# A change to a kernel

A Trainium2 kernel in raw Bass. Each change is traced through the code before it is run; then its result is given, and at the end why.

## The inputs

The reference program's inputs, by name, type and shape:

~~~text
x: float32 [4, 512, 512]
fside_BxS2xS2_0: float32 [4, 512, 512]
ctx_1024: float32 [4, 512, 256]
L0_attn_q_weight: float32 [512, 512]
L0_attn_k_weight: float32 [512, 512]
L0_attn_v_weight: float32 [512, 512]
L0_attn_o_weight: float32 [512, 512]
L0_attn_q_bias: float32 [512]
L0_attn_k_bias: float32 [512]
L0_attn_v_bias: float32 [512]
L0_attn_o_bias: float32 [512]
L0_ffn_router_w: float32 [8, 512]
L0_ffn_w1: float32 [2048, 512]
L0_ffn_b1: float32 [2048]
L0_ffn_w2: float32 [512, 2048]
L0_ffn_b2: float32 [512]
~~~

## The kernel

This version passes the check below. Parts that the changes do not touch are left out, as marked.

~~~python
from contextlib import ExitStack
import concourse.bass as bass
from concourse import mybir
F32, BF16, U32, I32 = mybir.dt.float32, mybir.dt.bfloat16, mybir.dt.uint32, mybir.dt.int32
ALU, ACT, AX = mybir.AluOpType, mybir.ActivationFunctionType, mybir.AxisListType
RMAX = bass.bass_isa.ReduceOp.max
RABS = bass.bass_isa.ReduceOp.absmax
P = 128
B, S, D = 4, 512, 512
T = B * S
NT = T // P
CT = D // P
HEADS, DH = 32, 16
CHUNK = 64
NC = T // CHUNK
GH = 4
NG = HEADS // GH
NI = B * NG
# ... lines 19 to 24 stand in the diff
ST = SLOTS // P
FT = FF // P
FFH = D // 2
EPS = 1e-6
Q8 = 127.0
RING = 4
MROW = 96
Q_PARTS = (0, 0, 0, 1, 1, 2)
K_PARTS = (0, 1, 2, 0, 1, 0)
class Own:
    def __init__(self, eng, sem):
        self.eng, self.sem, self.n = eng, sem, 0
    def __call__(self, ins):
        self.n += 1
        ins.then_inc(self.sem, 1)
        self.eng.wait_ge(self.sem, self.n)
def decoder_kernel(nc, x, fside, ctxw, wq, wk, wv, wo, bq, bk, bv, bo, router, w1, b1, w2, b2, out, stop="all"):
    ctx = ExitStack()
    with ctx:
        def sb(name, shape, dt=F32):
            return ctx.enter_context(nc.sbuf_tensor(name, shape, dt))
        def sem(name):
            return ctx.enter_context(nc.semaphore(name))
        def dram(name, shape, dt=F32):
            return nc.dram_tensor(name, shape, dt, kind="Internal").ap()
        slab = [sb(f"slab{i}", [P, 8192]) for i in range(5)]
        X = slab[0][:, :].rearrange("p (t d) -> p t d", d=D)
        HT = slab[1][:, :].rearrange("p (b c t) -> p b c t", b=B, c=CT)
        QT = slab[2][:, 0:4096].bitcast(BF16).rearrange("p (b c t) -> p b c t", b=B, c=CT)
        QTF = slab[2][:, 0:4096].bitcast(BF16)
        XF = [slab[2][:, 4096:6144], slab[2][:, 6144:8192], slab[1][:, 6144:8192]]
        SPLIT = slab[1][:, 0:6144].bitcast(BF16).rearrange("p (r s t) -> p r s t", r=2, s=3)
# ... lines 57 to 60 left out
        V = slab[4][:, :].rearrange("p (b g k c) -> p b g k c", b=B, g=NG, k=KB)
        CBB = slab[3][:, :].rearrange("p (t d) -> p t d", d=D)
        QP = slab[2][:, 0:4096].bitcast(BF16).rearrange("p (r h q) -> p r h q", r=RING, h=GH)
        KP = slab[2][:, 4096:8192].bitcast(BF16).rearrange("p (r h q) -> p r h q", r=RING, h=GH)
        PROB = slab[3][:, :].rearrange("p (k h q) -> p k h q", k=KB, h=GH)
        CTX = slab[1][:, :].rearrange("p (g q) -> p g q", q=S)
        H2 = slab[1][:, :].rearrange("p (t d) -> p t d", d=D)
        DIN = (D, FFH)
        def tiles(n, lo, width, dt=F32):
            a = slab[n][:, lo:lo + (width * 4 if dt == F32 else width * 2)]
            a = a if dt == F32 else a.bitcast(dt)
            return a.rearrange("p (t d) -> p t d", t=4)
        def turned(n, lo, w):
            return slab[n][:, lo:lo + w * 2].bitcast(BF16).rearrange("p (i t) -> p i t", i=w // P)
        LSTEPS = 2 * B
# ... lines 76 to 100 left out
        XG = slab[2][:, 0:4096].rearrange("p (t d) -> p t d", d=D)
        XGT = slab[2][:, 4096:8192].rearrange("p (c t) -> p c t", c=CT)
        HID = [slab[n][:, :].rearrange("p (j t) -> p j t", t=S) for n in range(2)]
# ... lines 104 to 106 left out
        HB = sb("HB", [P, 4, D])
        SWV, SWO = sb("SWV", [P, D]), sb("SWO", [P, D])
        identf, ones = sb("identf", [P, P]), sb("ones", [P, P])
        identb = sb("identb", [P, P], BF16)
        CXS = HB[:, 0:2]
        VST = HB[:, 2:4].rearrange("p r (k h c) -> p r k h c", k=KB, h=GH)
        stats = sb("stats", [P, NT, 6])
        mv = sb("mv", [P, NT, 2])
        ve, rstd, half = sb("ve", [P, NT]), sb("rstd", [P, NT]), sb("half", [P, NT])
# ... lines 116 to 132 left out
        def route(*shape, dt=F32):
            n = 1
            for d in shape:
                n *= d
            words = n if dt != BF16 else n // 2
            a = wbf[:, at[0]:at[0] + words]
            at[0] += words
            if dt != F32:
                a = a.bitcast(dt)
            names = "abcd"[:len(shape)]
# ... lines 143 to 149 stand in the diff
        idxf = route(2, NT)
        iota8 = route(E, dt=F32)
        OH = route(2 * NT, E)
        OHB = route(2 * NT, E, dt=BF16)
        CUMA, CUMB, TOT = route(2 * NT, E), route(2 * NT, E), route(2 * NT, E)
        cnt, keep = route(2 * NT), route(2 * NT)
        wgt, anyk = route(NT), route(NT)
# ... lines 157 to 166 stand in the diff
        YR = WOT[:, 1:3]
        PS = ctx.enter_context(nc.psum_tensor("PS", [P, 8, 512], F32))
# ... lines 169 to 175 stand in the diff
        def bc(ap):
            return ap.unsqueeze(2).broadcast_to([P, ap.shape[1], CHUNK])
        def by_chunk(ap):
# ... lines 179 to 185 stand in the diff
        x_in = [sem(f"x_in{b}") for b in range(B)]
        w_in = [sem(f"w_in{m}") for m in range(4)]
        b_in, bcol_in = sem("b_in"), sem("bcol_in")
        dve_own, pool_own, act_own = sem("dve_own"), sem("pool_own"), sem("act_own")
        consts = sem("consts")
        sw_ready, w_scaled, wi_ready, wb_tr, wo_tr, wb_out, wo_out = (
            sem(n) for n in ("sw_ready", "w_scaled", "wi_ready", "wb_tr", "wo_tr", "wb_out", "wo_out"))
        ve_ready, rstd_ready, rows_ready, rows_tr, rows_out = (
            sem(n) for n in ("ve_ready", "rstd_ready", "rows_ready", "rows_tr", "rows_out"))
        tm_ready, tmax_ready, qs_ready, q_dve, q_act, q_step, q_pool = (
            sem(n) for n in ("tm_ready", "tmax_ready", "qs_ready", "q_dve", "q_act", "q_step", "q_pool"))
        cbt_ready, dg_ready, swrow_ready, swrow_out, cb_ready, ab_ready, cbrow_ready, cvd_out, cbb_in = (
            sem(n) for n in ("cbt_ready", "dg_ready", "swrow_ready", "swrow_out", "cb_ready", "ab_ready", "cbrow_ready", "cvd_out",
                             "cbb_in"))
        qk_mm, qk_scaled, qk_added, qk_h, qk_r, qk_m, qk_l = (
            sem(n) for n in ("qk_mm", "qk_scaled", "qk_added", "qk_h", "qk_r", "qk_m", "qk_l"))
        split_out = sem("split_out")
        v_mm, v_scaled, v_added = sem("v_mm"), sem("v_scaled"), sem("v_added")
        at_ready = sem("at_ready")
        qk_in = [sem(f"qk_in{r}") for r in range(RING)]
        s_ready, s_free, ms_ready, mt_ready, mt_copied = (
            sem(n) for n in ("s_ready", "s_free", "ms_ready", "mt_ready", "mt_copied"))
        mrow_in = [sem("mrow_in0"), sem("mrow_in1")]
        st_ready, probs, vst_ready, pv_done, cx_copied = (
            sem(n) for n in ("st_ready", "probs", "vst_ready", "pv_done", "cx_copied"))
        cx_out = [sem("cx_out0"), sem("cx_out1")]
        den_in, rd_ready, rb_mm = (sem(n) for n in ("den_in", "rd_ready", "rb_mm"))
        norm_done = sem("norm_done")
        bo_in, o_mm, o_scaled, o_added, x1_done = (sem(n) for n in ("bo_in", "o_mm", "o_scaled", "o_added", "x1_done"))
        lw_in = [sem(f"lw_in{n}") for n in range(4)]
        l_max, l_maxt, l_ratio, l_root, l_diag, l_row, l_xs, l_scale, l_scaled, l_xq, l_wq, l_qt, l_rowt, l_out = (
            sem("l_" + n) for n in ("max", "maxt", "ratio", "root", "diag", "row", "xs", "scale", "scaled", "xq", "wq", "qt",
                                    "rowt", "out"))
# ... lines 219 to 229 stand in the diff
            for i in range(RING):
                body(i, i, True)
            with eng.Fori(1, NI // RING - 1) as n:
                for r in range(RING):
                    body(n * RING + r, r, True)
            for i in range(NI - RING, NI):
                body(i, i % RING, i + 1 < NI)
        ORDER = [(0, 0), (1, 0), (0, 1), (1, 1), (2, 0), (2, 1), (3, 0), (3, 1)]
        DONE = {k: ORDER.index((k, 1)) for k in range(KB)}
        LEAD = [[("S", 1 + (2 * s + 4 + e) // 16, (2 * s + 4 + e) % 16) for e in range(2)]
# ... lines 240 to 248 left out
        def turns(i, lo=0, hi=len(TURN)):
            for n in range(lo, hi):
# ... lines 251 to 258 left out
        def _(sp):
# ... lines 260 to 271 left out
            for b in range(B):
                sp.dma_start(X[:, 4 * b:4 * b + 4], x[b].rearrange("(t p) d -> p t d", p=P)).then_inc(x_in[b], 16)
# ... lines 274 to 280 left out
            sp.wait_ge(cvd_out, 16)
            sp.wait_ge(cb_ready, 3)
            for u in range(2):
                sp.dma_start(CBB[64 * u:64 * u + 64],
                             CVD[0].rearrange("(t u) d -> u t d", u=2)[u:u + 1].broadcast_to([64, NT, D])).then_inc(cbb_in, 16)
            for k in range(8):
                m, o = k // 4, k % 4
                sp.wait_ge(qk_l, k + 1)
                for s in range(3):
                    sp.dma_start(QKS[m][s].rearrange("(b g) r q -> (g r) b q", b=B)[P * o:P * o + P],
                                 SPLIT[:, k % 2, s].rearrange("p (b q) -> p b q", b=B)).then_inc(split_out, 16)
            sp.wait_ge(v_mm, NT)
            sp.wait_ge(split_out, 16 * 24)
            def load_qk(i, r):
                row = 0
                for count in (3, 2, 1):
                    for m, dst in enumerate((QP, KP)):
                        part = Q_PARTS[row // DH]
                        src = QKS[m][part:part + 1] if m == 0 else QKS[m][0:count]
                        src = src[:, bass.ds(i, 1)].rearrange("s a (j h) q -> (s a) j (h q)", h=GH)
                        if m == 0:
                            src = src.broadcast_to([count, DH, GH * S])
                        sp.dma_start(dst[row:row + DH * count, r].rearrange("p h q -> p (h q)"),
                                     src).then_inc(qk_in[r], 16)
                    row += DH * count
            for i in range(3):
                load_qk(i, i)
            def body(i, r, more):
# ... lines 309 to 312 left out
                g = (i - r % 2) // 2 if isinstance(i, int) else (i - r % 2) * S
                for h in range(GH):
                    p0 = 64 * (r % 2) + DH * h
                    dst = CTX[p0:p0 + DH, g] if isinstance(i, int) else slab[1][p0:p0 + DH, bass.ds((i - r % 2) * (S // 2), S)]
# ... lines 317 to 321 left out
            sp.dma_start(HB[:, 0], DEN).then_inc(den_in, 16)
# ... lines 323 to 335 left out
            sp.dma_start(RWRAW[0:E], router).then_inc(rw_in, 16)
            sp.dma_start(b1col[:, :], b1.rearrange("(j p) -> p j", p=P), allow_slow_non_contiguous=True).then_inc(b12_in, 16)
            sp.dma_start(b2row, b2.unsqueeze(0).broadcast_to([P, D])).then_inc(b12_in, 16)
            sp.wait_ge(x2_done, 3)
            sp.dma_start(WRAW1, w1.rearrange("(j p) d -> p j d", p=P)).then_inc(w1_in, 16)
            for k, b in enumerate((0, 2, 1, 3)):
                sp.wait_ge(x2_done, k + 1)
                sp.dma_start(out[b].rearrange("(t p) d -> p t d", p=P), X[:, 4 * b:4 * b + 4]).then_inc(x2_out, 16)
            sp.wait_ge(sid_ready, 1)
            sp.dma_start(METAD.rearrange("(t p) k -> p t k", p=P), SMETA).then_inc(meta_init, 16)
            sp.wait_ge(wt_tr, 16)
            sp.dma_start(WRAW2, w2.rearrange("(o p) f -> p o f", p=P)).then_inc(w2_in, 16)
            sp.wait_ge(meta_out, 16 * NT)
            sp.dma_start(SMETA, METAD.rearrange("(t p) k -> p t k", p=P)).then_inc(meta_in, 16)
            sp.wait_ge(y_out, 16 * ST)
            if stop == "ctx":
                sp.wait_ge(norm_done, 16)
                for b in range(B):
                    sp.dma_start(out[b].rearrange("(c p) q -> p c q", p=P), CTX[:, 4 * b:4 * b + 4]).then_inc(dump, 16)
                sp.wait_ge(dump, 64)
        @block.gpsimd
        def _(pool):
            own = Own(pool, pool_own)
            own(nc.gpsimd.memset(identf[:, :], 0.0))
            nc.gpsimd.affine_select(out=identf[:, :], in_=identf[:, :], compare_op=ALU.not_equal, fill=1.0, base=0,
                                    pattern=[[-1, P]], channel_multiplier=1).then_inc(consts, 1)
            own(nc.gpsimd.memset(half[:, :], -0.5))
# ... lines 363 to 371 stand in the diff
                pool.wait_ge(qs_ready, k)
                lo = Q_DVE + Q_ACT
                flat, v = quantised(lo, BCN)
                rounding = rnd[:, 0:1].broadcast_to([P, flat.shape[1]])
                own(nc.gpsimd.tensor_tensor(v, v, bc(small["cbias"][:, lo:]), ALU.subtract))
                own(nc.gpsimd.tensor_tensor(v, v, bc(small["inv"][:, lo:]), ALU.mult))
                own(nc.gpsimd.tensor_tensor(flat, flat, rounding, ALU.add))
                own(nc.gpsimd.tensor_tensor(flat, flat, rounding, ALU.subtract))
                nc.gpsimd.tensor_tensor(by_chunk(QTF[:, CHUNK * lo:]), v, bc(small["pws"][:, lo:]),
                                        ALU.mult).then_inc(q_pool, 1)
            inv_std(1)
# ... lines 383 to 389 left out
            def third(k):
                pool.wait_ge(qk_m, k + 1)
                nc.gpsimd.tensor_tensor(SPLIT[:, k % 2, 2], XF[k % 3], SPLIT[:, k % 2, 1],
                                        ALU.subtract).then_inc(qk_l, 1)
            pool.wait_ge(cbb_in, 32)
            for t in range(NT):
# ... lines 396 to 398 left out
                nc.gpsimd.tensor_tensor(V[:, t // KB, :, t % KB], HB[:, t % 4].rearrange("p (g c) -> p g c", g=NG),
                                        CBB[:, t].rearrange("p (g c) -> p g c", g=NG), ALU.add).then_inc(v_added, 1)
# ... lines 401 to 403 left out
            def body(i, r, more):
                wait(pool, pv_done, KB * (i - 1))
                src = slab[4][:, bass.ds(i * (KB * 64), KB * 64)].rearrange("p (k h j) -> p k h j", k=KB, h=GH)
                for k in range(KB):
# ... lines 408 to 411 left out
            nc.gpsimd.tensor_copy(SPREAD.rearrange("p (r j) -> p r j", j=DH),
                                  identf[:, :].unsqueeze(2).broadcast_to([P, P, DH])).then_inc(consts, 1)
            quantise(2)
            pool.wait_ge(cbb_in, 64)
            for t in range(NT):
                pool.wait_ge(o_scaled, t + 1)
                nc.gpsimd.tensor_tensor(HB[:, t % 4], HB[:, t % 4], CBB[:, t], ALU.add).then_inc(o_added, 1)
            inv_std(2)
            own(nc.gpsimd.memset(ls[:, :], 0.5))
            def root(n):
                w = width(n) // P
                pool.wait_ge(l_ratio, n + 1)
                nc.gpsimd.tensor_tensor(lsi[:, 0:w], lr[:, 0:w], ls[:, 0:w], ALU.pow).then_inc(l_root, 1)
            for n in range(LSTEPS):
                root(n)
            inv_std(3)
            own(nc.gpsimd.memset(tri[:, :], 1.0))
            own(nc.gpsimd.affine_select(out=tri[:, :], in_=tri[:, :], compare_op=ALU.is_ge, fill=0.0, base=0,
                                        pattern=[[1, P]], channel_multiplier=-1))
# ... lines 431 to 437 stand in the diff
            nc.gpsimd.tensor_copy(iota8, dest[:, 0:E]).then_inc(sid_ready, 1)
            pool.wait_ge(dest_ready, 1)
            pool.wait_ge(meta_init, 16)
            for t in range(NT):
                nc.gpsimd.indirect_dma_start(METAD, bass.IndirectOffsetOnAxis(dest[:, t:t + 1], 0), META[:, t], None,
                                             bounds_check=SLOTS - 1, oob_is_err=False).then_inc(meta_out, 16)
            pool.wait_ge(wt_tr, 32)
            nc.gpsimd.memset(XG, 0.0).then_inc(xg_zero, 1)
            pool.wait_ge(xg_zero, 1)
            pool.wait_ge(sid_ready, 3)
            pool.wait_ge(x2_out, 16 * B)
# ... lines 449 to 456 stand in the diff
                                             bounds_check=T - 1, oob_is_err=False).then_inc(y_out, 16)
        @block.vector
        def _(dve):
            own = Own(dve, dve_own)
            dve.wait_ge(consts, 1)
            own(nc.vector.tensor_copy(identb[:, :], identf[:, :]))
            def weight(m):
                dve.wait_ge(w_in[m], 16 if m >= 2 else 128)
# ... lines 465 to 483 stand in the diff
                    nc.vector.tensor_scalar(HB[:, t % 4], X[:, t], mv[:, t, 0:1], rstd[:, t:t + 1],
                                            ALU.subtract, ALU.mult).then_inc(rows_ready, 1)
            def extremes(b):
                lo, hi = b * BCN // B, (b + 1) * BCN // B
                _, v = quantised(lo, hi)
                nc.vector.tensor_reduce(small["mx"][:, lo:hi], v, AX.X, ALU.max)
                own(nc.vector.tensor_reduce(small["mn"][:, lo:hi], v, AX.X, ALU.min))
            def quantise(k):
                s = small
                flat = {n: s[n][:, :] for n in s}
                own(nc.vector.tensor_tensor(flat["sc"], flat["mx"], flat["mn"], ALU.add))
# ... lines 495 to 498 left out
                nc.vector.tensor_reduce(tm[:, :].rearrange("p (b n) -> p b n", b=B),
                                        s["cmax"][:, :].rearrange("p (b c n) -> p b n c", b=B, c=CT), AX.X,
                                        ALU.max).then_inc(tm_ready, 1)
                nc.vector.tensor_copy(flat["mn"].rearrange("p (c b n) -> p c b n", b=B, c=CT),
# ... lines 503 to 505 left out
                def each_tile(ap):
                    return ap[:, :].rearrange("p (b n) -> p b n", b=B).unsqueeze(2).broadcast_to([P, B, CT, NC // B])
                def four(ap):
                    return ap[:, :].rearrange("p (b c n) -> p b c n", b=B, c=CT)
                own(nc.vector.tensor_copy(four(s["mx"]), each_tile(tmaxb)))
                for j in range(7):
                    own(nc.vector.scalar_tensor_tensor(flat["ind"], flat["cmax"], 2.0 ** (7 - j), flat["mx"],
                                                       ALU.mult, ALU.is_gt))
                    own(nc.vector.scalar_tensor_tensor(flat["pw"], flat["ind"], 1.0, flat["pw"], ALU.add, ALU.mult))
# ... lines 515 to 523 left out
                if k == 2:
                    dve.wait_ge(cb_ready, 4)
                    dve.wait_ge(bo_in, 16)
                    nc.vector.tensor_tensor(cbrow[:, :], PS[0:NC, 7, :], cbrow[:, :], ALU.add).then_inc(cbrow_ready, 1)
                part, v = quantised(0, Q_DVE)
                own(nc.vector.tensor_tensor(v, v, bc(s["cbias"][:, 0:Q_DVE]), ALU.subtract))
                own(nc.vector.tensor_tensor(v, v, bc(s["inv"][:, 0:Q_DVE]), ALU.mult))
                own(nc.vector.tensor_scalar(part, part, ROUND, ROUND, ALU.add, ALU.subtract))
                nc.vector.tensor_tensor(by_chunk(QTF[:, 0:CHUNK * Q_DVE]), v, bc(s["pws"][:, 0:Q_DVE]),
# ... lines 533 to 543 left out
            for n, (m, row) in enumerate(((2, SWV), (3, SWO))):
                for o in range(CT):
                    ins = nc.vector.tensor_scalar(HB[:, 2 * n].rearrange("p (o q) -> p o q", o=CT)[:, o], identf[:, :],
                                                  sw[:, m, o:o + 1], None, ALU.mult)
                    ins.then_inc(dg_ready, 1)
            for b in range(B):
                dve.wait_ge(rows_out, KB * (b + 1))
# ... lines 551 to 555 left out
            for m in range(2):
                nc.vector.tensor_tensor(AQ[:, m], s0[:, :].unsqueeze(1).broadcast_to([P, CT, NC]),
                                        sw[:, m].unsqueeze(2).broadcast_to([P, CT, NC]), ALU.mult)
                own(nc.vector.tensor_tensor(BQ[:, m], PS[:, m, 0:CT * NC].rearrange("p (o n) -> p o n", n=NC),
                                            bcol[:, m].unsqueeze(2).broadcast_to([P, CT, NC]), ALU.add))
# ... lines 561 to 563 left out
            nc.vector.tensor_tensor(cbrow[:, :], PS[0:NC, 2, :], cbrow[:, :], ALU.add).then_inc(cbrow_ready, 1)
# ... lines 565 to 568 left out
            def rest(k):
                dve.wait_ge(qk_h, k + 1)
                nc.vector.tensor_tensor(XF[k % 3], XF[k % 3], SPLIT[:, k % 2, 0], ALU.subtract).then_inc(qk_r, 1)
            def v_rows(t):
# ... lines 573 to 575 left out
                nc.vector.scalar_tensor_tensor(HB[:, t % 4], PS[:, v_bank(t)], s0col[:, t:t + 1], SWV[:, :],
                                               ALU.mult, ALU.mult).then_inc(v_scaled, 1)
            for k in range(8):
                m, o = k // 4, k % 4
                dve.wait_ge(qk_mm, k + 1)
                if k >= 3:
                    dve.wait_ge(qk_l, k - 2)
                ps = PS[:, 4 * (k % 2):4 * (k % 2) + 4].rearrange("p a (n k) -> p (a n) k", k=CHUNK)
                v = by_chunk(XF[k % 3])
# ... lines 585 to 598 stand in the diff
                    if kind == "M":
                        continue
                    ring = (r + TURN[n][1]) % RING
                    dve.wait_ge(s_ready, 16 * j + m + 1)
                    nc.vector.tensor_reduce(NM[:, ring, m:m + 1], PS[:, SBANK[n % 3], :], AX.X, ALU.max,
                                            negate=True).then_inc(s_free, 1)
                    if m % 8 == 7:
# ... lines 606 to 616 left out
            nc.vector.reciprocal(HB[:, 1], HB[:, 0]).then_inc(rd_ready, 1)
            for c in cx_out:
                dve.wait_ge(c, 5 * 16 * (NI // 2))
            for n in range(B * CT):
# ... lines 621 to 626 left out
            def residual(t):
                dve.wait_ge(o_added, t + 1)
                nc.vector.tensor_tensor(X[:, t], X[:, t], HB[:, t % 4], ALU.add).then_inc(x1_done, 1)
            for t in range(NT):
                dve.wait_ge(o_mm, t + 1)
                if t >= 4:
                    dve.wait_ge(x1_done, t - 3)
                nc.vector.scalar_tensor_tensor(HB[:, t % 4], PS[:, t % 4], s0col[:, t:t + 1], SWO[:, :],
                                               ALU.mult, ALU.mult).then_inc(o_scaled, 1)
                if t >= 2:
                    residual(t - 2)
# ... lines 638 to 644 stand in the diff
                if layer(n) == 0:
                    for t in range(4 * batch(n), 4 * batch(n) + 4):
                        ins = nc.vector.tensor_scalar(H2[:, t], X[:, t], mv[:, t, 0:1], rstd[:, t:t + 1], ALU.subtract,
                                                      ALU.mult)
                    own(ins)
                dve.wait_ge(lw_in[n % 4], 16 * (n // 4 + 1))
                own(nc.vector.tensor_reduce(LWM[c][:, 0:w], wi.rearrange("p t d -> p d t"), AX.X, ALU.max,
                                            apply_absolute_value=True))
                nc.vector.tensor_reduce(LXM[c][:, 0:w], xi.rearrange("p t d -> p d t"), AX.X, ALU.max,
                                        apply_absolute_value=True).then_inc(l_max, 1)
                dve.wait_ge(l_maxt, n + 1)
                own(nc.vector.tensor_reduce(lmax[:, :, 0:ic], PS[:, 4 * c:4 * c + 2, 0:w].rearrange(
                    "p a (i q) -> p a i q", q=P), AX.X, ALU.max))
# ... lines 658 to 664 left out
                for a, col in enumerate((lsi, lr)):
                    for i in range(ic):
                        nc.vector.tensor_scalar(DIAG[c][:, a, P * i:P * i + P], identf[:, :], col[:, i:i + 1], None,
# ... lines 668 to 672 left out
            def steps_of_rounding(n):
                c, xi, wi = chain(n), xin(n), LW[chain(n)][layer(n)]
                dve.wait_ge(l_xs, n + 1)
                own(nc.vector.tensor_reduce(lmax[:, 0], xi, AX.X, ALU.max, apply_absolute_value=True))
                own(nc.vector.tensor_reduce(lmax[:, 1], wi, AX.X, ALU.max, apply_absolute_value=True))
# ... lines 678 to 680 left out
                for t in range(4):
                    ins = nc.vector.tensor_scalar(xi[:, t], xi[:, t], lin[c][:, 0, t:t + 1], ROUND, ALU.mult, ALU.add)
                own(ins)
                nc.vector.tensor_scalar(LXQ[c][layer(n)], xi, ROUND, None, ALU.subtract).then_inc(l_xq, 1)
                for o in range(CT):
                    nc.vector.tensor_scalar(DIAG[c][:, 2, P * o:P * o + P], identf[:, :], lsc[c][:, 1, o:o + 1], None,
# ... lines 687 to 694 left out
            def finish(n):
                c = chain(n)
                if layer(n) == 0:
                    dve.wait_ge(l_silu, 2 * (n // 4) + c + 1)
                    own(nc.vector.tensor_tensor(LA[c], LH[c][:, :, 0:FFH], LH[c][:, :, FFH:D], ALU.mult))
                else:
                    b = batch(n)
# ... lines 702 to 707 stand in the diff
                    product(n - 1)
                steps_of_rounding(n)
                if n:
                    finish(n - 1)
            product(LSTEPS - 1)
# ... lines 713 to 722 stand in the diff
            own(nc.vector.tensor_reduce(mxl, PR, AX.X, ALU.add))
# ... lines 724 to 732 stand in the diff
                                        idxf.rearrange("p k t -> p (k t)").unsqueeze(2).broadcast_to([P, 2 * NT, E]),
                                        ALU.is_equal))
            nc.vector.tensor_copy(OHB, OH).then_inc(oh_ready, 1)
            def prefix(total, a, b, count):
                src, step = total, 1
                while step < count:
                    dst = a if src is not a else b
                    own(nc.vector.tensor_copy(dst[:, 0:step], src[:, 0:step]))
                    own(nc.vector.tensor_tensor(dst[:, step:count], src[:, step:count], src[:, 0:count - step], ALU.add))
# ... lines 742 to 744 left out
            own(nc.vector.tensor_copy(TOT, PS[:, 3, 0:2 * NT * E].rearrange("p (t e) -> p t e", e=E)))
            at_end = prefix(TOT, CUMA, CUMB, 2 * NT)
            own(nc.vector.tensor_tensor(TOT, at_end, TOT, ALU.subtract))
            own(nc.vector.tensor_tensor(CUMB, PS[:, 2, 0:2 * NT * E].rearrange("p (t e) -> p t e", e=E), TOT, ALU.add))
            own(nc.vector.tensor_tensor(CUMA, CUMB, OH, ALU.mult))
            own(nc.vector.tensor_reduce(cnt, CUMA, AX.X, ALU.add))
            own(nc.vector.tensor_scalar(keep, cnt, float(CAP), None, ALU.is_le))
            own(nc.vector.tensor_tensor(anyk, keep[:, 0:NT], keep[:, NT:2 * NT], ALU.max))
            nc.vector.tensor_copy(anyb, anyk).then_inc(any_ready, 1)
# ... lines 754 to 759 stand in the diff
            own(nc.vector.tensor_tensor(wgt, at_end, wgt, ALU.subtract))
            own(nc.vector.tensor_tensor(mxl, PS[:, 4, 0:NT], wgt, ALU.add))
            own(nc.vector.scalar_tensor_tensor(mxl, mxl, -1.0 - 2 * SLOTS, anyk, ALU.add, ALU.mult))
# ... lines 763 to 773 stand in the diff
                dve.wait_ge(f2_mm, t + 1)
                own(nc.vector.tensor_tensor(YR[:, t % 2], PS[:, 4 + t % 2], b2row, ALU.add))
                nc.vector.scalar_tensor_tensor(XG[:, t], YR[:, t % 2], SMETA[:, t, 1:2], XG[:, t], ALU.mult,
                                               ALU.add).then_inc(y_ready, 1)
        @block.tensor
        def _(pe):
            pe.wait_ge(consts, 2)
            pe.wait_ge(dve_own, 1)
            def weight(m):
# ... lines 783 to 789 left out
                for o in range(CT):
                    for i in range(CT):
                        ins = nc.tensor.transpose(PS[:, i, P * o:P * o + P], WR[:, m % 2, o, P * i:P * i + P], identf[:, :])
                ins.then_inc(wo_tr, 1)
            def norm(k, count=NT):
                for t in range(count):
# ... lines 796 to 799 left out
                    for c in range(CT):
                        ins = nc.tensor.transpose(PS[:, 6 + t % 2, P * c:P * c + P], HB[:, t % 4, P * c:P * c + P], identf[:, :])
# ... lines 802 to 810 left out
            for n in range(2):
                nc.tensor.matmul(PS[:, 3 + n, :], ones[:, :], HB[:, 2 * n], start=True, stop=True).then_inc(swrow_ready, 1)
# ... lines 813 to 826 left out
            for k in range(8):
# ... lines 828 to 833 left out
                                               QT[:, q, i], start=i == 0, stop=i == CT - 1)
                ins.then_inc(qk_mm, 1)
                if k:
                    pe.wait_ge(qk_scaled, k)
                for t in (2 * k, 2 * k + 1):
                    for i in range(CT):
                        ins = nc.tensor.matmul(PS[:, v_bank(t), :], QT[:, t // 4, i, P * (t % 4):P * (t % 4) + P],
# ... lines 841 to 847 stand in the diff
                    while isinstance(i, int) and i + TURN[n - back][1] - (n < back) >= NI:
                        back += 3
                    before, ago, unit = TURN[n - back]
                    j3 = i + ago - (n < back)
                    if before == "S":
                        wait(pe, s_free, 16 * j3 + unit + 1)
                    else:
# ... lines 855 to 863 left out
                    nc.tensor.matmul(PS[:, SBANK[n % 3], :], QP[0:MROW, ring, h, P * t:P * t + P], KP[0:MROW, ring, h, :],
                                     start=True, stop=True).then_inc(s_ready, 1)
            def context(i, r, k):
# ... lines 867 to 870 left out
                for h in range(GH):
                    ins = nc.tensor.matmul(PS[32 * h:32 * h + 32, 6, :], VST[:, r % 2, k, h, :], PROB[:, k, h, :],
                                           start=k == 0, stop=k == KB - 1)
                ins.then_inc(pv_done, 1)
            def body(i, r, more):
                lo = 0
                for s, (k, pair) in enumerate(ORDER):
# ... lines 878 to 880 left out
                    for h in range(2):
                        ins = nc.tensor.matmul(PS[:, 2 + 2 * (s % 2) + h, :],
                                               KP[0:MROW + 2, r, 2 * pair + h, P * k:P * k + P],
                                               QP[0:MROW + 2, r, 2 * pair + h, :], start=True, stop=True)
                    ins.then_inc(st_ready, 1)
                    ahead(i, r, lo, lo + 1)
# ... lines 887 to 890 left out
                    ahead(i, r, lo + 1, lo + len(LEAD[s]))
                    lo += len(LEAD[s])
# ... lines 893 to 901 left out
            for n in range(B * CT):
                if n >= 8:
                    pe.wait_ge(norm_done, n - 7)
                nc.tensor.matmul(PS[:, n % 8], SPREAD[:, P * n:P * n + P], HB[:, 1],
                                 start=True, stop=True).then_inc(rb_mm, 1)
            pe.wait_ge(norm_done, B * CT)
# ... lines 908 to 922 left out
            def turn_maxima(n):
# ... lines 924 to 927 left out
                for a, m in enumerate((LXM[c], LWM[c])):
                    for i in range(width(n) // P):
                        ins = nc.tensor.transpose(PS[:, 4 * c + a, P * i:P * i + P], m[:, P * i:P * i + P], identf[:, :])
# ... lines 931 to 937 left out
            def turn(n, k):
# ... lines 939 to 943 left out
                for i in range(width(n) // P):
                    for t in range(4):
                        ins = nc.tensor.transpose(ps[:, S * i + P * t:S * i + P * t + P],
# ... lines 947 to 964 left out
                                               LWT[c][layer(n)][:, i], start=i == 0, stop=i == ic - 1)
                    ins.then_inc(l_mm, 1)
            pe.wait_ge(l_h, 8 * B)
            norm(2)
            pe.wait_ge(rw_in, 16)
            for i in range(CT):
                ins = nc.tensor.transpose(PS[:, 0, E * i:E * i + E], RWRAW[0:E, P * i:P * i + P], identf[0:E, 0:E])
# ... lines 972 to 982 stand in the diff
                    pe.wait_ge(wt_out, j - 1)
                for i in range(CT):
                    ins = nc.tensor.transpose(PS[:, 6 + j % 2, P * i:P * i + P], WRAW1[:, j, P * i:P * i + P], identf[:, :])
                ins.then_inc(wt_tr, 1)
            pe.wait_ge(oh_ready, 1)
            for a, m in enumerate((tri, onesb)):
                nc.tensor.matmul(PS[:, 2 + a, 0:2 * NT * E], m[:, :], OHB.rearrange("p t e -> p (t e)"), start=True,
# ... lines 990 to 994 left out
            for j in range(FT):
                pe.wait_ge(wt_out, FT + j - 1)
                for o in range(CT):
                    ins = nc.tensor.transpose(PS[:, 6 + j % 2, P * o:P * o + P], WRAW2[:, o, P * j:P * j + P], identf[:, :])
                ins.then_inc(wt_tr, 1)
            pe.wait_ge(wt_out, 2 * FT)
            norm(3, ST)
            pe.wait_ge(rows_out, 2 * NT + ST)
            pe.wait_ge(dest_ready, 1)
            for h in range(2):
                for j in range(FT):
# ... lines 1006 to 1008 left out
                    for i in range(CT):
                        ins = nc.tensor.matmul(PS[:, n % 4], W1T[:, i, P * j:P * j + P], XGT[:, i, S * h:S * h + S],
# ... lines 1011 to 1022 left out
        def _(act):
# ... lines 1024 to 1028 left out
            def norm(k, dst=HT, count=NT):
                for t in range(count):
                    n = NT * (k - 1) + t
                    act.wait_ge(rows_tr, n + 1)
                    nc.scalar.activation(HT[:, t // 4, :, P * (t % 4):P * (t % 4) + P] if dst is HT
# ... lines 1034 to 1046 left out
            def quantise(k):
                lo, hi = Q_DVE, Q_DVE + Q_ACT
                a, _ = quantised(lo, hi)
                act.wait_ge(qs_ready, k)
                for bias, scale in ((small["ind"], None), (None, small["inv"])):
                    for q in range(lo, hi):
# ... lines 1053 to 1055 left out
                    count_q[0] += hi - lo
# ... lines 1057 to 1060 left out
                for q in range(lo, hi):
# ... lines 1062 to 1072 left out
            round_weight(2)
            round_weight(3)
            weight(2)
            weight(3)
            quantise(1)
            def second(k):
                act.wait_ge(qk_r, k + 1)
                nc.scalar.activation(SPLIT[:, k % 2, 1], XF[k % 3], ACT.Copy).then_inc(qk_m, 1)
# ... lines 1081 to 1092 stand in the diff
                act.wait_ge(mt_ready, 2 * j + pair + 1)
                wait(act, mrow_in[pair], 16 * j)
                nc.scalar.activation(MT[:, pair], MTP, ACT.Copy).then_inc(mt_copied, 1)
                act.wait_ge(mt_copied, 2 * j + pair + 1)
                act.dma_start(QP[MROW:MROW + 2, r % RING, 2 * pair:2 * pair + 2].rearrange("a h (t q) -> a (h t) q", q=P),
                              MT[:, pair]).then_inc(mrow_in[pair], 16)
            def copy_context(i, r):
                act.wait_ge(pv_done, KB * i + KB)
                wait(act, cx_out[r % 2], 40 * (i - r % 2))
                nc.scalar.activation(CXS[:, r % 2], PS[:, 6, :], ACT.Copy).then_inc(cx_copied, 1)
            def body(i, r, more):
                for s, (k, pair) in enumerate(ORDER):
                    act.wait_ge(st_ready, 8 * i + s + 1)
                    if pair == 0:
                        wait(act, pv_done, KB * (i - 1) + k + 1)
# ... lines 1108 to 1122 left out
            for n in range(LSTEPS):
# ... lines 1124 to 1134 left out
                for k, dst in enumerate((LXT, LWT)):
                    ps = PS[:, 4 * c + 2 * (1 - k):4 * c + 2 * (1 - k) + 2].rearrange("p a b -> p (a b)").bitcast(BF16)
                    act.wait_ge(l_qt, 2 * n + k + 1)
                    nc.scalar.activation(dst[c][a], ps[:, 0:4 * width(n)].rearrange("p (i t) -> p i t", t=S),
                                         ACT.Copy).then_inc(l_out, 1)
            norm(2)
            act.wait_ge(lg_ready, 1)
            nc.scalar.activation(PR, LG, ACT.Exp).then_inc(lg_exp, 1)
            act.wait_ge(l_xs, 2 * B)
            for j in range(FT):
                act.wait_ge(wt_tr, j + 1)
                nc.scalar.activation(W1T[:, :, P * j:P * j + P], PS[:, 6 + j % 2].rearrange("p (c q) -> p c q", c=CT),
                                     ACT.Copy).then_inc(wt_out, 1)
            for j in range(FT):
                act.wait_ge(wt_tr, FT + j + 1)
                nc.scalar.activation(W2T[:, j], PS[:, 6 + j % 2], ACT.Copy).then_inc(wt_out, 1)
            norm(3, XGT, ST)
            act.wait_ge(b12_in, 32)
            act.wait_ge(x2_out, 16 * B)
# ... lines 1154 to 1177 left out
~~~

## The check

Each version is built for the chip and then run in the instruction-level simulator with its race detector on. The run must end, and the outputs must be finite and agree with the reference within bounds. A version can fail by a data race, a semaphore race, a deadlock, NaN or inf, wrong values, a read of memory that it has not written, or a refusal by the build. The simulator fills memory that was never written with NaN and refuses most reads of bytes that still belong to an earlier tile.

## Change 1, to the kernel above

~~~diff
--- before.py
+++ after.py
@@ -19,6 +19,7 @@
 KB = S // P
 QMAX = 7.0
 ROUND = 12582912.0
+TWO_ONES = 1.0 + 0x3F80 / 2.0 ** 23
 LN_EPS = 1e-5
 E, CAP, FF = 8, 128, 2048
 SLOTS = E * CAP
@@ -143,7 +144,7 @@
             return a.rearrange(f"p ({' '.join(names)}) -> p {' '.join(names)}",
                                **{k: v for k, v in zip(names[1:], shape[1:])}) if len(shape) > 1 else a
         tri, onesb = route(P, dt=BF16), route(P, dt=BF16)
-        RWT = route(CT, E)
+        RWT = route(CT, 32)
         LG, PR = route(NT, E), route(NT, E)
         mxl = route(NT)
         TOP, IDX = route(NT, E), route(NT, E, dt=U32)
@@ -157,10 +158,11 @@
         anyb = route(NT, dt=BF16)
         ra, rb = route(NT), route(NT)
         dest = route(NT, dt=U32)
-        META = route(NT, 2)
-        SMETA = route(ST, 2)
+        META = route(NT, 4)
+        SMETA = route(ST, 4)
         sid = route(ST, dt=U32)
         RWRAW = route(D)
+        LGT = route(S)
         assert at[0] <= 4096
         b1col = sb("b1col", [P, FT])
         b2row = WOT[:, 0]
@@ -169,7 +171,7 @@
         WTRB = PS[:, 4:6, :].rearrange("p a b -> p (a b)").bitcast(BF16).rearrange("p (i o) -> p i o", i=CT)
         QKS = [dram(f"{n}_split", [3, NI, GH * DH, S], BF16) for n in "qk"]
         CVD = [dram(f"chunk_bias_rows{n}", [NC, D]) for n in range(2)]
-        METAD = dram("slot_tokens", [SLOTS, 2])
+        METAD = dram("slot_tokens", [SLOTS, 4])
         CBT = small["mn"][:, :].rearrange("p (c n) -> p c n", c=CT)
         DEN = dram("denominators", [NI * GH, S])
         BCN = B * CT * (S // CHUNK)
@@ -179,7 +181,7 @@
             return ap.rearrange("p (n k) -> p n k", k=CHUNK)
         def over_channels(ap):
             return ap[:, :].rearrange("p (b c n) -> p c b n", b=B, c=CT)
-        Q_DVE, Q_ACT = 72, 24
+        Q_DVE, Q_ACT = 73, 22
         def quantised(lo, hi):
             a = slab[1][:, CHUNK * lo:CHUNK * hi]
             return a, by_chunk(a)
@@ -219,11 +221,12 @@
         l_mm, l_h, l_silu, l_diagw = sem("l_mm"), sem("l_h"), sem("l_silu"), sem("l_diagw")
         x2_done, x2_out, w1_in, w2_in, b12_in, rw_in, meta_init = (
             sem(n) for n in ("x2_done", "x2_out", "w1_in", "w2_in", "b12_in", "rw_in", "meta_init"))
-        wt_tr, wt_out, rwt_ready, logit_mm, lg_ready, lg_exp = (
-            sem(n) for n in ("wt_tr", "wt_out", "rwt_ready", "logit_mm", "lg_ready", "lg_exp"))
+        lgt_ready, logit_tr, wt_tr, wt_out, rwt_ready, logit_mm, lg_ready, lg_exp = (
+            sem(n) for n in ("lgt_ready", "logit_tr", "wt_tr", "wt_out", "rwt_ready", "logit_mm", "lg_ready", "lg_exp"))
         oh_ready, cum_ready, any_ready, rank_ready, dest_ready, meta_out, meta_in = (
             sem(n) for n in ("oh_ready", "cum_ready", "any_ready", "rank_ready", "dest_ready", "meta_out", "meta_in"))
-        sid_ready, xg_in, xg_zero = sem("sid_ready"), sem("xg_in"), sem("xg_zero")
+        sid_ready, xg_zero = sem("sid_ready"), sem("xg_zero")
+        xg_in = [sem(f"xg_in{t}") for t in range(ST)]
         f1_mm, gelu_out, f2_mm, y_ready, y_out = (sem(n) for n in ("f1_mm", "gelu_out", "f2_mm", "y_ready", "y_out"))
         dump = sem("dump")
         def steps(eng, body):
@@ -363,9 +366,9 @@
             nc.gpsimd.memset(ones[:, :], 1.0).then_inc(consts, 1)
             own(nc.gpsimd.memset(rnd[:, 0:1], ROUND))
             nc.gpsimd.memset(rnd[:, 1:2], -ROUND).then_inc(consts, 1)
-            def inv_std(k, n=NT):
+            def inv_std(k):
                 pool.wait_ge(ve_ready, k)
-                nc.gpsimd.tensor_tensor(rstd[:, 0:n], ve[:, 0:n], half[:, 0:n], ALU.pow).then_inc(rstd_ready, 1)
+                nc.gpsimd.tensor_tensor(rstd[:, :], ve[:, :], half[:, :], ALU.pow).then_inc(rstd_ready, 1)
             def quantise(k):
                 pool.wait_ge(tm_ready, k)
                 nc.gpsimd.partition_all_reduce(tmaxb[:, :], tm[:, :], P, RMAX).then_inc(tmax_ready, 1)
@@ -431,7 +434,7 @@
             own(nc.gpsimd.memset(onesb[:, :], 1.0))
             own(nc.gpsimd.iota(sid, pattern=[[0, ST]], base=T, channel_multiplier=0))
             own(nc.gpsimd.tensor_copy(SMETA[:, :, 0], sid))
-            nc.gpsimd.memset(SMETA[:, :, 1], 0.0).then_inc(sid_ready, 1)
+            nc.gpsimd.memset(SMETA[:, :, 1:4], 0.0).then_inc(sid_ready, 1)
             own(nc.gpsimd.iota(dest, pattern=[[P, NT]], base=0, channel_multiplier=1))
             own(nc.gpsimd.tensor_copy(META[:, :, 0], dest))
             own(nc.gpsimd.iota(dest[:, 0:E], pattern=[[1, E]], base=0, channel_multiplier=0))
@@ -449,8 +452,7 @@
             rows = out.rearrange("b s d -> (b s) d")
             for t in range(ST):
                 nc.gpsimd.indirect_dma_start(XG[:, t], None, rows, bass.IndirectOffsetOnAxis(sid[:, t:t + 1], 0),
-                                             bounds_check=T - 1, oob_is_err=False).then_inc(xg_in, 16)
-            inv_std(4, ST)
+                                             bounds_check=T - 1, oob_is_err=False).then_inc(xg_in[t], 16)
             for t in range(ST):
                 pool.wait_ge(y_ready, t + 1)
                 nc.gpsimd.indirect_dma_start(rows, bass.IndirectOffsetOnAxis(sid[:, t:t + 1], 0), XG[:, t], None,
@@ -465,19 +467,22 @@
                 own(nc.vector.tensor_reduce(wamax[:, :], WR[:, m % 2], AX.X, ALU.max, apply_absolute_value=True))
                 own(nc.vector.tensor_scalar(sw[:, m], wamax[:, :], 1.0 / QMAX, 1e-9, ALU.mult, ALU.max))
                 nc.vector.reciprocal(swi[:, m], sw[:, m]).then_inc(sw_ready, 1)
-            def moments(rows, count, k, have=0):
-                for t in range(have, count):
-                    if k == 1 and t % 4 == 0:
-                        dve.wait_ge(x_in[t // 4], 16)
-                    ins = nc.vector.bn_stats(stats[:, t], rows[:, t])
+            def statistics(lo, hi):
+                for t in range(lo, hi):
+                    ins = nc.vector.bn_stats(stats[:, t], X[:, t])
                 own(ins)
-                for t in range(count):
+            def moments(k):
+                for t in range(NT):
                     ins = nc.vector.bn_aggr(mv[:, t], stats[:, t])
                 own(ins)
-                nc.vector.tensor_scalar(ve[:, 0:count], mv[:, 0:count, 1], LN_EPS, None, ALU.add).then_inc(ve_ready, 1)
+                nc.vector.tensor_scalar(ve[:, :], mv[:, :, 1], LN_EPS, None, ALU.add).then_inc(ve_ready, 1)
                 dve.wait_ge(rstd_ready, k)
             def norm(k):
-                moments(X, NT, (1, 3)[k - 1])
+                if k == 1:
+                    for b in range(B):
+                        dve.wait_ge(x_in[b], 16)
+                        statistics(KB * b, KB * b + KB)
+                moments((1, 3)[k - 1])
                 for t in range(NT):
                     if t >= 4:
                         dve.wait_ge(rows_tr, NT * (k - 1) + t - 3)
@@ -585,14 +590,14 @@
                 nc.vector.tensor_tensor(v, ps, bc(AQ[:, m, o]), ALU.mult).then_inc(qk_scaled, 1)
                 v_rows(2 * k)
                 v_rows(2 * k + 1)
+                if k:
+                    rest(k - 1)
                 dve.wait_ge(qk_scaled, k + 1)
                 nc.vector.tensor_tensor(v, v, bc(BQ[:, m, o]), ALU.add).then_inc(qk_added, 1)
-                if k:
-                    rest(k - 1)
             rest(7)
-            dve.wait_ge(split_out, 16 * 24)
-            dve.wait_ge(qk_l, 8)
-            nc.vector.memset(KP[MROW:MROW + 2], 1.0).then_inc(at_ready, 1)
+            for r in range(2):
+                dve.wait_ge(qk_l, 7 + r)
+                nc.vector.memset(XF[r][MROW:MROW + 2], TWO_ONES).then_inc(at_ready, 1)
             dve.wait_ge(qk_r, 8)
             def maxima(i, r, lo=0):
                 for kind, j, m, n in turns(i, lo):
@@ -638,7 +643,8 @@
             residual(NT - 2)
             residual(NT - 1)
             dve.wait_ge(x1_done, NT)
-            moments(X, NT, 2)
+            statistics(0, NT)
+            moments(2)
             def scales(n):
                 c, w, xi, wi = chain(n), width(n), xin(n), LW[chain(n)][layer(n)]
                 ic = w // P
@@ -702,6 +708,8 @@
                     dve.wait_ge(l_h, 4 * n + 4)
                     nc.vector.tensor_tensor(X[:, 4 * b:4 * b + 4], X[:, 4 * b:4 * b + 4], LH[c], ALU.add
                                             ).then_inc(x2_done, 1)
+                    dve.wait_ge(x2_done, 2 * (n // 4) + c + 1)
+                    statistics(4 * b, 4 * b + 4)
             for n in range(LSTEPS):
                 scales(n)
                 if n:
@@ -713,10 +721,14 @@
             finish(LSTEPS - 1)
             dve.wait_ge(x2_done, B)
             norm(2)
+            own(nc.vector.memset(RWT, 0.0))
             dve.wait_ge(rwt_ready, 1)
-            nc.vector.tensor_copy(RWT, PS[:, 0, 0:CT * E].rearrange("p (c e) -> p c e", e=E)).then_inc(rwt_ready, 1)
+            nc.vector.tensor_copy(RWT[:, :, 0:E], PS[:, 0, 0:CT * E].rearrange("p (c e) -> p c e", e=E)).then_inc(rwt_ready, 1)
             dve.wait_ge(logit_mm, 1)
-            own(nc.vector.tensor_copy(LG, PS[:, 1, 0:NT * E].rearrange("p (t e) -> p t e", e=E)))
+            nc.vector.tensor_copy(LGT, PS[:, 1, :]).then_inc(lgt_ready, 1)
+            dve.wait_ge(logit_tr, 1)
+            own(nc.vector.tensor_copy(LG.rearrange("p (b q) e -> p b q e", b=B),
+                                      PS[:, 0].rearrange("p (q b e) -> p b q e", b=B, e=32)[:, :, :, 0:E]))
             own(nc.vector.tensor_reduce(mxl, LG, AX.X, ALU.max))
             nc.vector.tensor_tensor(LG, LG, mxl.unsqueeze(2).broadcast_to([P, NT, E]), ALU.subtract).then_inc(lg_ready, 1)
             dve.wait_ge(lg_exp, 1)
@@ -724,9 +736,11 @@
             own(nc.vector.reciprocal(wgt, mxl))
             own(nc.vector.tensor_tensor(PR, PR, wgt.unsqueeze(2).broadcast_to([P, NT, E]), ALU.mult))
             for t in range(NT):
-                own(nc.vector.max(TOP[:, t], PR[:, t]))
+                ins = nc.vector.max(TOP[:, t], PR[:, t])
+            own(ins)
             for t in range(NT):
-                own(nc.vector.max_index(IDX[:, t], TOP[:, t], PR[:, t]))
+                ins = nc.vector.max_index(IDX[:, t], TOP[:, t], PR[:, t])
+            own(ins)
             own(nc.vector.tensor_copy(idxf, IDX[:, :, 0:2].rearrange("p t k -> p k t")))
             dve.wait_ge(sid_ready, 2)
             own(nc.vector.tensor_tensor(OH, iota8.unsqueeze(1).broadcast_to([P, 2 * NT, E]),
@@ -754,6 +768,8 @@
             own(nc.vector.tensor_tensor(cnt[:, 0:NT], keep[:, 0:NT], TOP[:, :, 0], ALU.mult))
             own(nc.vector.tensor_tensor(cnt[:, NT:2 * NT], keep[:, NT:2 * NT], TOP[:, :, 1], ALU.mult))
             own(nc.vector.tensor_tensor(META[:, :, 1], cnt[:, 0:NT], cnt[:, NT:2 * NT], ALU.add))
+            own(nc.vector.tensor_copy(META[:, :, 2], mv[:, :, 0]))
+            own(nc.vector.tensor_copy(META[:, :, 3], rstd[:, :]))
             dve.wait_ge(rank_ready, 2)
             own(nc.vector.tensor_copy(wgt, PS[:, 5, 0:NT]))
             at_end = prefix(wgt, ra, rb, NT)
@@ -763,11 +779,10 @@
             nc.vector.tensor_scalar(dest, mxl, float(2 * SLOTS), None, ALU.add).then_inc(dest_ready, 1)
             dve.wait_ge(meta_in, 16)
             nc.vector.tensor_copy(sid, SMETA[:, :, 0]).then_inc(sid_ready, 1)
-            dve.wait_ge(xg_in, 16 * ST)
-            moments(XG, ST, 4)
             for t in range(ST):
+                dve.wait_ge(xg_in[t], 16)
                 dve.wait_ge(rows_tr, 2 * NT + t - 3)
-                nc.vector.tensor_scalar(HB[:, t % 4], XG[:, t], mv[:, t, 0:1], rstd[:, t:t + 1],
+                nc.vector.tensor_scalar(HB[:, t % 4], XG[:, t], SMETA[:, t, 2:3], SMETA[:, t, 3:4],
                                         ALU.subtract, ALU.mult).then_inc(rows_ready, 1)
             dve.wait_ge(b12_in, 32)
             for t in range(ST):
@@ -841,7 +856,7 @@
                                                WB[:, 2, i], start=i == 0, stop=i == CT - 1)
                     ins.then_inc(v_mm, 1)
             pe.wait_ge(v_scaled, NT)
-            pe.wait_ge(at_ready, 1)
+            pe.wait_ge(at_ready, 2)
             def ahead(i, r, lo, hi):
                 for kind, j, m, n in turns(i, lo, hi):
                     back = 3
@@ -972,11 +987,15 @@
             ins.then_inc(rwt_ready, 1)
             pe.wait_ge(rwt_ready, 2)
             pe.wait_ge(rows_out, 2 * NT)
-            for t in range(NT):
-                for i in range(CT):
-                    ins = nc.tensor.matmul(PS[:, 1, E * t:E * t + E], HT[:, t // 4, i, P * (t % 4):P * (t % 4) + P], RWT[:, i], start=i == 0,
-                                           stop=i == CT - 1)
+            for i in range(CT):
+                for b in range(B):
+                    ins = nc.tensor.matmul(PS[32 * b:32 * b + 32, 1, :], RWT[:, i], HT[:, b, i], start=i == 0, stop=i == CT - 1,
+                                           tile_position=(0, 32 * b))
             ins.then_inc(logit_mm, 1)
+            pe.wait_ge(lgt_ready, 1)
+            for q in range(KB):
+                ins = nc.tensor.transpose(PS[:, 0, P * q:P * q + P], LGT[:, P * q:P * q + P], identf[:, :])
+            ins.then_inc(logit_tr, 1)
             pe.wait_ge(w1_in, 16)
             for j in range(FT):
                 if j >= 2:
@@ -1081,12 +1100,12 @@
             act.wait_ge(q_dve, 3)
             act.wait_ge(q_pool, 1)
             for k in range(8):
+                if k:
+                    second(k - 1)
                 act.wait_ge(qk_added, k + 1)
                 if k >= 2:
                     act.wait_ge(split_out, 48 * (k - 1))
                 nc.scalar.activation(SPLIT[:, k % 2, 0], XF[k % 3], ACT.Copy).then_inc(qk_h, 1)
-                if k:
-                    second(k - 1)
             second(7)
             act.wait_ge(v_added, NT)
             def copy_maxima(j, r, pair):
~~~

### Trace

1. Hunks in order.
- Constant `TWO_ONES`.
- `RWT` becomes (4, 32), `META`/`SMETA` become 4 wide, and `LGT = route(S)` is new, all in `wbf`. `METAD` becomes [1024, 4].
- `Q_DVE, Q_ACT` go from 72, 24 to 73, 22.
- New semaphores `lgt_ready` and `logit_tr`; `xg_in` becomes one per tile.
- Pool: `inv_std` loses `n`, the fourth call goes, the `SMETA` memset widens, and gathers increment `xg_in[t]`.
- Vector: `statistics`/`moments` are split, with statistics taken in `finish`.
- Vector q/k loop: `rest(k - 1)` moves ahead of the add. The `KP` memset becomes two fp32 memsets of `XF[r]`, and its `split_out` wait goes.
- Vector router: `LGT` copy, `LG` from bank 0, fewer waits in top-k, `META` columns 2 and 3, final norm from `SMETA`.
- Tensor: `at_ready` 2; logits as 32-row column tiles in bank 1, then transposes into bank 0.
- Scalar: `second(k - 1)` moves ahead of the `qk_added` and `split_out` waits.

2. Space in `wbf`, in words: tri and onesb 128, RWT 128, LG and PR 256, mxl 16, TOP and IDX 256, idxf 32, iota8 8, OH 256, OHB 128, CUMA/CUMB/TOT 768, cnt and keep 64, wgt and anyk 32, anyb 8, ra and rb 32, dest 16, META 64, SMETA 32, sid 8, RWRAW 512, LGT 512. The sum is 3256. `assert at[0] <= 4096` holds if `at[0]` starts at 0; the starting line is left out.

3. Quantisation split: BCN = 4·4·8 = 128. Vector takes 73 chunks [0, 73), Scalar 22 [73, 95), Pool 33 [95, 128). Every printed range comes from the two names, so there is neither gap nor overlap.

4. Does the fp32 memset give bf16 ones in `KP`? `1.0 + 0x3F80 / 2**23` has bits 0x3F803F80, two bf16 ones. XF[0] is slab2 words 4096..6143 and XF[1] is 6144..8191, together all of `KP`. Partitions 96..97 start at a legal quadrant. XF[0] is last used at k=6 and XF[1] at k=7. `dve.wait_ge(qk_l, 7 + r)` waits for `third(6)`, then `third(7)`, their last readers. The `split_out` DMAs read slab1, and `load_qk` writes rows 0..95 only. `pe.wait_ge(at_ready, 2)` covers both memsets. Closed.

5. Router logits. Each `PS[32 * b:32 * b + 32, 1, :]` is one quadrant with 512 fp32, one bank. The four groups interleave over i, and the Trainium skill's PSUM page gives the zero region as bank × written quadrants, so four `start` flags do not clear each other. The column tile 32b matches the output partition. `RWT` is zeroed under `own`, then columns 0..7 are copied, so the stationary operand is fully written. The transpose of block q puts token p of tile 4b+q, expert e, at column 128q+32b+e; the `(q b e)` view of the `LG` copy reads exactly that. Bank 0 was read by the `RWT` copy, which `pe.wait_ge(rwt_ready, 2)` follows. Closed.

6. `META` columns 2 and 3 copy `mv` and `rstd` after `norm(2)`; with the fourth `moments` gone nothing printed overwrites them. Pool waits `dest_ready` before scattering. Empty slots keep zeros from `SMETA[:, :, 1:4]`, giving (0-0)·0 = 0. `xg_in[t]` gates each read of `XG[:, t]`. The removed `inv_std(4, ST)` and `moments(XG, ST, 4)` go together. Closed.

7. Early statistics: `finish` runs layer-1 steps, which the formula `2 * (n // 4) + c + 1` numbers 1, 2, 3, 4 for n = 2, 3, 6, 7, consistent with `x2_done`. `stats` was last read in `moments(2)`, under `own`. `chain` and `batch` are left out, but the printed count is consistent.

8. Does the q/k reorder deadlock? At k, Vector's `rest(k-1)` needs `qk_h` ≥ k, from Scalar's iteration k-1, which needs `qk_added` ≥ k, incremented in Vector's iteration k-1. Scalar's `second(k-1)` needs `qk_r` ≥ k, from that `rest`, ahead of the add it no longer depends on. For k=3, `dve.wait_ge(qk_l, 1)` needs `third(0)`, fed by `second(0)` in Scalar's iteration 1. No cycle.

9. What else did the old Scalar order guarantee? `SPLIT[:, k % 2]` has two slots, read by three DMAs per k, all on one semaphore: `.then_inc(split_out, 16)`, 48 per step. Scalar guards reuse with `act.wait_ge(split_out, 48 * (k - 1))`, meaning steps 0..k-2 have left. Before, that wait preceded `second(k-1)`. Step k-1's DMAs need `sp.wait_ge(qk_l, k)`, hence `third(k-1)`, hence `qk_m` ≥ k, hence `second(k-1)`. So at the wait only steps 0..k-2 could have incremented, a maximum of 48(k-1), and the wait needed all of them.

10. New order, k=2: `second(1)` runs first and raises `qk_m` to 2. Pool's `third(1)` raises `qk_l` to 2, and SP passes `sp.wait_ge(qk_l, k + 1)` for its k=1 and issues three more DMAs. Scalar meanwhile reaches `wait_ge(split_out, 48)`. Six DMAs can now feed the count: 48 from step 0 and 48 from step 1. Does SP order them? Its loop waits only on `qk_l`. Does Pool? `third` waits only on `qk_m`. Does `qk_added` ≥ 3 help? Vector's chain never waits on `split_out` there.

11. Does one queue order the completions? The Trainium skill's DMA page says completion is not FIFO per issuing engine, and that two in-flight DMAs sharing one semaphore can fill each other's count. So 48 can be reached with part of step 0 outstanding, and `qk_h` for k=2 then overwrites `SPLIT[:, 0, 0]` under step 0's read. The same holds at a middle trip, k=5: wait 192, possible 240; and the last, k=7: wait 288, possible 336.

12. Does `second(k-1)` itself write a busy slot? It writes `SPLIT[(k-1)%2, 1]`, whose earlier reader is step k-3; iteration k-1 waited 48(k-2), nominally enough, but that wait has the same ambiguity. The later `sp.wait_ge(split_out, 16 * 24)` is the full total and is sound.

13. Weighing: layouts, space, logits, metadata and statistics close on printed lines. The reordered Scalar loop leaves `split_out` waited at a partial count while the next step's unordered DMAs may increment it, from k=2 on. The possible overwrite of `SPLIT` follows from that same wait, so the ambiguous wait is met first. The forecast is a semaphore race on `split_out`; the remaining doubt is whether the detector counts same-queue DMAs as ordered.

Verdict before the run: it fails with a semaphore race (chance of passing: 24 in 100).

### Result

The version failed with a semaphore race.

~~~text
SemaphoreRace: SP (I-90) increments semaphore 149:split_out from 48 to 64 and is not ordered after Activation (I-6147)'s wait for it >= 48, which can be met by SP (I-86) (incremented it to 16), SP (I-87) (incremented it to 32), SP (I-88) (incremented it to 48) and also by SP (I-87) (incremented it to 32), SP (I-88) (incremented it to 48) and this update: on hardware the wait may pass after either.
~~~

## Trying a fix

Step 10 found it: Activation I-6147 is the k=2 wait for `split_out` >= 48. I-86 to I-88 are the three DMAs of step 0, and I-90, from 48 to 64, belongs to step 1, which `second(1)` releases before that wait.

~~~diff
--- before.py
+++ after.py
@@ -1101,9 +1101,9 @@
             act.wait_ge(q_pool, 1)
             for k in range(8):
+                if k >= 2:
+                    act.wait_ge(split_out, 48 * (k - 1))
                 if k:
                     second(k - 1)
                 act.wait_ge(qk_added, k + 1)
-                if k >= 2:
-                    act.wait_ge(split_out, 48 * (k - 1))
                 nc.scalar.activation(SPLIT[:, k % 2, 0], XF[k % 3], ACT.Copy).then_inc(qk_h, 1)
             second(7)
~~~

Step k-1's DMAs now follow the wait through `second(k - 1)`, `qk_m`, `third` and `qk_l`, so only steps 0 to k-2 supply 48(k-1). `second(k - 1)` still precedes the `qk_added` wait. No cycle arises: step k-2 needs only `second(k - 2)`, issued one iteration earlier. No count or space total changes. The remaining risk is a later fault, in the router logits or the metadata, hidden by this one. Chance of passing: 85 in 100.

The patched version passed the check.

The run confirms the forecast: the patched version passed, and no second fault showed; it was not run on a chip. The patch cures the fault. It gives up part of the change: `second(k - 1)` again waits for steps 0 to k-2 to leave. Another place is the semaphore itself, one per slot as in `qk_in[r]`. "needs only `second(k - 2)`" is false: its DMAs also need `third(k - 2)`, which `pool.wait_ge(qk_m, k + 1)` lets run. The lines where Pool calls `third` are left out, so that no cycle arises there rests on the run, which ended.

## Why change 1 failed

The rule is in the message and in the Trainium skill's DMA page: DMAs in flight on one semaphore can fill each other's count, and completion is not FIFO per issuer. Before the change the wait preceded `second(k - 1)`, so step k-1 could not increment, and 48(k-1) was the largest total possible.

A chip could be harmed (not run): with one SDMA engine lagging and others ahead, Scalar overwrites `SPLIT[:, 0, 0]` while step 0 is still being read.

The trace in hindsight. Steps 9 to 11 decided it, and they hold: 9 names what the old order guaranteed, 10 finds the six DMAs behind the wait for 48, and 11 applies the shared-semaphore rule. Recounted: the space sum is 3256 words; chunks 73, 22 and 33 total 128; the waits are 192 at k=5 and 288 at k=7, against possible 240 and 336.

The result settles step 13's doubt: the detector does not treat DMAs of one SP queue as ordered in their increments. Step 2 rested on an unseen starting value of `at[0]`, and step 7 on the left-out `chain` and `batch`; the patched version keeps both unchanged and passes.

To carry over. When a call is moved ahead of a partial-count wait on a DMA semaphore, check whether that call releases further DMAs that increment the same semaphore. Each increment that the wait does not count must be ordered after the wait, or after the completion of the increments that it counts; one issue queue gives neither order.
